# A change to a kernel

A Trainium2 kernel in Tile. Each change is traced through the code before it is run; then its result is given, and at the end why.

## The inputs

From the reference program:

~~~python
kernel_name = 'mk_prb_d2_jaxref_r8_4517a7'
~~~

The reference program's inputs, by name, type and shape:

~~~text
L0_attn_h: float32 [16, 256, 128]
L0_attn_Wqvk: float32 [128, 384]
L0_attn_Wo: float32 [128, 128]
L0_ffn_router_w: float32 [8, 128]
L0_ffn_router_b: float32 [8]
L0_ffn_W: float32 [8, 128, 256]
L0_ffn_V: float32 [8, 128, 256]
L0_ffn_W_out: float32 [8, 256, 128]
L1_attn_Wq: float32 [8, 16, 16]
L1_attn_Wk: float32 [8, 16, 16]
L1_attn_Wv: float32 [8, 16, 16]
L1_attn_W1: float32 [128, 128]
L1_attn_W2: float32 [128, 128]
L1_attn_gn_w: float32 [128]
L1_attn_gn_b: float32 [128]
L1_ffn_Wr: float32 [128, 8]
L1_ffn_br: float32 [8]
L1_ffn_W1: float32 [8, 128, 512]
L1_ffn_b1: float32 [8, 512]
L1_ffn_W2: float32 [8, 512, 128]
L1_ffn_b2: float32 [8, 128]
~~~

## The kernel

This version passes the check below. Parts that the changes do not touch are left out, as marked.

~~~python
import math
from contextlib import ExitStack
from functools import partial
import numpy as np
import concourse.bass as bass
import concourse.tile as tile
from concourse import mybir
from concourse.masks import make_identity
from concourse._compat import with_exitstack
F32 = mybir.dt.float32
BF16 = mybir.dt.bfloat16
I32 = mybir.dt.int32
AF = mybir.ActivationFunctionType
ALU = mybir.AluOpType
AX = mybir.AxisListType
PSUM = bass.MemoryType.PSUM
DRAM = bass.MemoryType.DRAM
P = 128
EPS = 1e-5
NEG = -1.0e30
H0 = 16
E = 8
CAP = 256
NCH = CAP // 128
DH = 256
H1 = 8
FF = 512
NFC = FF // P
TOP_P = 0.8
@with_exitstack
def two_layer_kernel(
    ctx: ExitStack,
# ... lines 33 to 55 left out
):
    nc = tc.nc
    B, S, D = h.shape
    N = B * S
    NT = N // P
    NBLK = NT // 4
    assert S == 2 * P and D == P
    x_dram = h.rearrange("b s d -> (b s) d").rearrange("(t p) d -> p t d", p=P)
    o_dram = out.rearrange("b s d -> (b s) d").rearrange("(t p) d -> p t d", p=P)
    const = ctx.enter_context(tc.tile_pool(name="const", bufs=1))
    xpool = ctx.enter_context(tc.tile_pool(name="xpool", bufs=1))
    w1pool = ctx.enter_context(tc.tile_pool(name="w1pool", bufs=1))
    dram = ctx.enter_context(tc.tile_pool(name="dram", bufs=1, space=DRAM))
    def bc(ap, shape):
        return ap.to_broadcast(list(shape))
    x = xpool.tile([P, NT, D], F32)
    wqvk_sb = w1pool.tile([P, 3 * D], F32)
# ... lines 73 to 76 left out
    ident = const.tile([P, P], F32)
    make_identity(nc, ident)
    ident_bf = const.tile([P, P], BF16)
    nc.vector.tensor_copy(ident_bf, ident)
    ones = const.tile([P, P], F32)
    nc.vector.memset(ones, 1.0)
    before = const.tile([P, P], F32)
    nc.gpsimd.affine_select(
        out=before, in_=ones, compare_op=ALU.is_gt, fill=0.0, base=0, pattern=[[1, P]], channel_multiplier=-1
    )
    cmask = const.tile([P, 4, P], BF16)
    nc.vector.memset(cmask, 0.0)
    nc.gpsimd.affine_select(
        out=cmask, in_=cmask, compare_op=ALU.is_ge, fill=NEG, base=0, pattern=[[0, 4], [-1, P]], channel_multiplier=1
    )
    hm16 = const.tile([P, 2], F32)
    nc.vector.tensor_reduce(hm16, ident.rearrange("p (g j r) -> p j g r", g=4, j=2), AX.XY, ALU.add)
    blk16 = const.tile([P, H1], F32)
    nc.vector.tensor_reduce(blk16, ident.rearrange("p (h r) -> p h r", h=H1), AX.X, ALU.add)
    lower = const.tile([P, E, E], BF16)
    lower_eq = const.tile([P, E, E], BF16)
    for m, cmp in ((lower, ALU.is_gt), (lower_eq, ALU.is_ge)):
        nc.vector.memset(m, 1.0)
        nc.gpsimd.affine_select(
            out=m, in_=m, compare_op=cmp, fill=0.0, base=0, pattern=[[1, E], [-1, E]], channel_multiplier=0
        )
    eid = const.tile([P, E], F32)
    nc.gpsimd.iota(eid, pattern=[[1, E]], base=0, channel_multiplier=0, allow_small_or_imprecise_dtypes=True)
    slots = const.tile([P, CAP], F32)
    nc.gpsimd.iota(slots, pattern=[[1, CAP]], base=0, channel_multiplier=0, allow_small_or_imprecise_dtypes=True)
    slotc = const.tile([P, NCH], F32)
    nc.gpsimd.iota(slotc, pattern=[[P, NCH]], base=0, channel_multiplier=1, allow_small_or_imprecise_dtypes=True)
    tile0 = const.tile([P, 1], F32)
    for j in range(4):
        nc.gpsimd.iota(
            tile0[32 * j : 32 * j + 32],
            pattern=[[0, 1]],
            base=0,
            channel_multiplier=P,
            allow_small_or_imprecise_dtypes=True,
        )
    carry = const.tile([P, E, NT], F32)
    nc.vector.memset(carry, 1.0)
    nc.vector.memset(carry[:, :, 0:1], 0.0)
    WR = D + E
    xtab = dram.tile([N + CAP, WR], F32)
    ytab = dram.tile([N + CAP, D], F32)
    big = ctx.enter_context(tc.tile_pool(name="big", bufs=1))
    wk = ctx.enter_context(tc.tile_pool(name="wk", bufs=2))
    ps = ctx.enter_context(tc.tile_pool(name="ps", bufs=8, space=PSUM))
    def bank(shape, name="sc"):
        return ps.tile(shape, F32, tag="sc", name=name)
    chain = {"on": False}
    class InOrder:
        def __init__(self, engine):
            self.engine = engine
            self.last = None
        def __getattr__(self, name):
            f = getattr(self.engine, name)
            def issue(*args, **kw):
                ins = f(*args, **kw)
                if chain["on"] and self.last is not None:
                    tc.add_manual_dep(
                        ins.ins,
                        self.last.name,
                        mybir.DependencyInfo(mybir.DependencyClass.NoSync, mybir.DependencyReason.DATA),
                        reason="order",
                    )
                self.last = ins.ins if chain["on"] else None
                return ins
            return issue
    pe, dve, act, pool, sp = (InOrder(e) for e in (nc.tensor, nc.vector, nc.scalar, nc.gpsimd, nc.sync))
    def matmul(*args, **kw):
        return pe.matmul(*args, **kw)
    def transpose(*args):
        return pe.transpose(*args)
    def tt(o, a, b, op, eng=None):
        (eng or dve).tensor_tensor(o, a, b, op)
    xnw = big.tile([P, NT, WR], F32, tag="xnw")
    xnT = big.tile([P, N], F32)
    def ln_stats(mv, t, k):
        st = wk.tile([P, 6], F32, tag="lnst", bufs=4, name="st")
        dve.bn_stats(st, x[:, t, :])
        dve.bn_aggr(mv[:, k, :], st)
    def rsqrt_of(o, var):
        n = o.shape[1]
        v = wk.tile([P, 32], F32, tag="nv", name="nv")[:, 0:n]
        z = wk.tile([P, 32], F32, tag="nz", name="nz")[:, 0:n]
        pool.tensor_scalar(v, var, EPS, None, ALU.add)
        pool.tensor_scalar(o.bitcast(I32), v.bitcast(I32), -0.5, 1597463007.0, ALU.mult, ALU.add)
        for _ in range(3):
            tt(z, o, o, ALU.mult, pool)
            tt(z, z, v, ALU.mult, pool)
            pool.tensor_scalar(z, z, -0.5, 1.5, ALU.mult, ALU.add)
            tt(o, o, z, ALU.mult, pool)
    def normalize(o, t, mv, rstd, k):
        dve.tensor_scalar(o, x[:, t, :], mv[:, k, 0:1], rstd[:, k : k + 1], ALU.subtract, ALU.mult)
    mv0 = big.tile([P, NT, 2], F32)
    rstd0 = big.tile([P, NT], F32)
    def transpose0(i):
        pT = bank([P, 4, P], "pT")
        for k in range(4):
            transpose(pT[:, k, :], xnw[:, 4 * i + k, 0:D], ident)
        act.copy(xnT[:, 512 * i : 512 * i + 512], pT.rearrange("p k n -> p (k n)"))
    def inverse0(i):
        ts = slice(4 * i, 4 * i + 4)
        rsqrt_of(rstd0[:, ts], mv0[:, ts, 1])
    def normalize0(i, ks):
        for t in range(4 * i + ks[0], 4 * i + ks[-1] + 1):
            normalize(xnw[:, t, 0:D], t, mv0, rstd0, t)
    wqk = w1pool.tile([P, 2, 2, P], F32)
    pool.memset(wqk, 0.0)
    r32 = w1pool.tile([P, 32], F32)
    dve.tensor_reduce(r32, ident.rearrange("p (j r) -> p r j", j=4), AX.X, ALU.add)
    km = w1pool.tile([P, 2], F32)
    dve.tensor_reduce(km, r32[:, 0:16].rearrange("p (a r) -> p a r", a=2), AX.X, ALU.add)
    qm = w1pool.tile([P, 2], F32)
    dve.tensor_scalar(qm, km, 1.0 / math.sqrt(D), None, ALU.mult)
    kone = r32[:, 16:17]
    spread = w1pool.tile([H0, H0, 8], F32)
    dve.tensor_copy(spread, bc(ident[0:H0, 0:H0].unsqueeze(2), [H0, H0, 8]))
    for i in range(2):
        for t in range(4 * i, 4 * i + 4):
# ... lines 200 to 210 left out
    wo_sb = w1pool.tile([P, D], F32)
    for s in range(2):
        for a in range(2):
            for j in range(4):
                r, hd = 64 * s + 32 * a + 8 * j, 8 * (8 * s + 2 * j + a)
                sp.dma_start(wo_sb[r : r + 8, :], Wo[hd : hd + 8, :])
    rw_sb = w1pool.tile([E, D], F32)
    sp.dma_start(rw_sb, router_w)
    rb_sb = w1pool.tile([P, E], F32)
    sp.dma_start(rb_sb, router_b.partition_broadcast(P))
    zeros = big.tile([P, 4 * D], F32)
    pool.memset(zeros, 0.0)
    sp.dma_start(xtab[N : N + CAP, :].rearrange("(p r) d -> p (r d)", p=P), zeros[:, 0 : 2 * WR])
    WV_sb = big.tile([P, 2, E, DH], F32, tag="WV")
    Wout_sb = big.tile([P, E, DH // P, D], F32)
    def loads0():
        for e in range(0, E, 4):
            es = slice(e, e + 4)
            for k, src in ((0, W), (1, V)):
                for c in range(2):
                    e2 = slice(e + 2 * c, e + 2 * c + 2)
                    sp.dma_start(WV_sb[:, k, e2], src[e2].rearrange("e d f -> d e f"))
                    yield
            for c in range(2):
                e2 = slice(e + 2 * c, e + 2 * c + 2)
                sp.dma_start(Wout_sb[:, e2], W_out[e2].rearrange("e (c p) d -> p e c d", p=P))
                yield
        for q in range(8):
            half = ytab[q * N // 8 : (q + 1) * N // 8, :].rearrange("(p r) d -> p (r d)", p=P)
            sp.dma_start(half, zeros)
            yield
    wst = w1pool.tile([P, 3, 16], F32)
    for i, wsrc in enumerate((Wq, Wk, Wv)):
        sp.dma_start(wst[:, i, :], wsrc.rearrange("h d e -> (h d) e"))
    rW1_sb = w1pool.tile([P, D], F32)
    sp.dma_start(rW1_sb, rW1)
    rW2_sb = w1pool.tile([P, D], F32)
    sp.dma_start(rW2_sb, rW2)
    gnw_sb = w1pool.tile([P, 1], F32)
    sp.dma_start(gnw_sb, gn_w.unsqueeze(1))
    gnb_sb = w1pool.tile([P, 1], F32)
    sp.dma_start(gnb_sb, gn_b.unsqueeze(1))
    wr_sb = w1pool.tile([P, E], F32)
    sp.dma_start(wr_sb, Wr)
    br_sb = w1pool.tile([P, E], F32)
    sp.dma_start(br_sb, br.partition_broadcast(P))
    b1_sb = w1pool.tile([E * NFC, P], F32)
    sp.dma_start(b1_sb, fb1.rearrange("e (c p) -> (e c) p", p=P))
    b2_sb = w1pool.tile([E, D], F32)
    sp.dma_start(b2_sb, fb2)
    vas = [w1pool.tile([P, 2, 8, 32], F32, name=f"va{k}") for k in range(3)]
    for va in vas:
        pool.memset(va, 1.0)
    def project(n):
        cols = slice(S * n, S * n + S)
        kU = wk.tile([P, 2, S], F32, tag="kU", name="kU")
        qM = wk.tile([P, 2, 2, S], F32, tag="qM", name="qM")
# ... lines 268 to 276 left out
    def project_v(n):
        pv = bank([P, 2, P], "pv")
        for t in range(2):
            matmul(
                pv[:, t, :],
                lhsT=xnT[:, S * n + t * P : S * n + t * P + P],
                rhs=wqvk_sb[:, D : 2 * D],
                start=True,
                stop=True,
            )
        va4 = vas[n % 3].rearrange("p k h (d a) -> p (k h) d a", a=4)
        dve.tensor_copy(va4[:, :, :, 0:2], pv.rearrange("p k (h a d) -> p (k h) d a", a=2, d=8))
    def top(ops, u, js, nm):
        kU, qM, _ = ops
        banks = {j: bank([P, 512], "top") for j in js}
        todo = {j: [] for j in js}
        for j in js:
# ... lines 294 to 300 left out
            else:
# ... lines 302 to 304 left out
                for a in range(2):
                    todo[j].append((out[:, a], qM[r, s, a, P:S], kU[r, s, :], False, S))
        def after():
            for j in js:
                if u == 0:
                    o = nm[:, 0].rearrange("p (h j) -> p h j", j=4)[:, :, j]
                    i = banks[j].rearrange("p (a k) -> p a k", k=P)
                else:
                    o = nm[:, 1].rearrange("p (h j) -> p h j", j=4)[:, 2 * u - 2 : 2 * u, j]
                    i = banks[j].rearrange("p (a k) -> p a k", a=2)
                dve.tensor_reduce(o, i, AX.X, ALU.max, negate=True)
        return todo, after
    def top_rows(ops, nm):
        qM = ops[1]
        pm = bank([16, S], "pm")
        for c in range(2):
            transpose(pm[:, c * P : c * P + P], nm[:, c, :], ident)
        mT = wk.tile([16, S], F32, tag="mT", name="mT")
        dve.tensor_copy(mT, pm)
        for s in range(2):
            for a in range(2):
                h0 = 8 * s + 4 * a
                sp.dma_start(qM[16:P:32, s, a, :], mT[h0 : h0 + 4, :])
    def weights(ops, u, js, pts):
        kU, qM, _ = ops
        if u not in pts:
            pts[u] = wk.tile([P, 4, 512], F32, tag="pt1" if u == 0 else "pt0", bufs=1 if u == 0 else 2, name="pt")
        pt = pts[u]
        banks = {j: bank([P, 512], "wts") for j in js}
        todo = {j: [] for j in js}
        for j in js:
# ... lines 336 to 340 left out
            else:
                s = u - 1
                todo[j].append((banks[j], kU[r, s, 0:P], qM[r, s].rearrange("p a k -> p (a k)"), True, 2 * S))
        def after():
            for j in js:
                act.activation(pt[:, j, :], banks[j], AF.Exp)
            diag = pt[:, js[0] : js[0] + 2, :]
            if u == 0:
                diag, m = diag.rearrange("p j (a q) -> p (j a) q", q=P), 8
            else:
                diag, m = diag.rearrange("p j (a q) -> p (j a) q", q=S)[:, :, 0:P], 4
            return pool.affine_select(
                out=diag,
                in_=diag,
                compare_op=ALU.is_ge,
                fill=0.0,
                base=0,
                pattern=[[0, m], [1, P]],
                channel_multiplier=-1,
            )
        return todo, after
    def together(*parts):
        todo = {}
        for t, _ in parts:
            todo.update(t)
        sent = dict.fromkeys(todo, 0)
        while any(todo.values()):
            j = min((k for k in todo if todo[k]), key=lambda k: sent[k])
            out, lhsT, rhs, start, n = todo[j].pop(0)
            matmul(out, lhsT=lhsT, rhs=rhs, start=start, stop=True, skip_group_check=True)
            sent[j] += n
        return [after() for _, after in parts]
    def values(ops, s, pts, num, dd):
# ... lines 374 to 391 left out
        sv = wk.tile([P, 2, S], F32, tag="sv", name="sv")
# ... lines 393 to 397 left out
    def denominators(dd):
        dc = wk.tile([P, 32], F32, tag="dc", name="dc")
        sp.dma_start(dc, dd.rearrange("r (c q) -> (r c) q", q=32))
        yield
        yield
        dr = wk.tile([P, 32], F32, tag="dr", name="dr")
        dve.reciprocal(dr, dc)
        di = dram.tile([H0, S], F32, tag="di", bufs=3, name="di")
        sp.dma_start(di.rearrange("r (c q) -> (r c) q", q=32), dr)
        yield
        yield
        den = wk.tile([H0, S], F32, tag="den", name="den")
        sp.dma_start(den, di)
        held["den"] = den
        yield
    def divide(num, den):
        pd = bank([P, S], "pd")
        matmul(pd, lhsT=spread.rearrange("r g d -> r (g d)"), rhs=den, start=True, stop=True)
        wv = wk.tile([P, S], F32, tag="wv", name="wv")
        tt(wv, num, pd, ALU.mult)
        return wv
    def project_out(n, wv):
        po = bank([P, 2, P], "po")
        for c in range(2):
            matmul(po[:, c, :], lhsT=wv[:, c * P : c * P + P], rhs=wo_sb, start=True, stop=True)
        t = 2 * n
        tt(x[:, t : t + 2, :], po, x[:, t : t + 2, :], ALU.add)
    idx = big.tile([P, E, NCH], I32)
    idx_f = big.tile([P, E, NCH], F32)
    def pairwise(v, tie, nt, tags):
        vj = bc(v.unsqueeze(2), [P, nt, E, E])
        vi = bc(v.unsqueeze(3), [P, nt, E, E])
        g = wk.tile([P, nt, E, E], BF16, tag=tags[0], name="pw_g")
        q = wk.tile([P, nt, E * E], BF16, tag=tags[1], name="pw_q")
        q4 = q.rearrange("p t (i j) -> p t i j", i=E)
        tt(g, vj, vi, ALU.is_gt)
        tt(q4, vj, vi, ALU.is_equal)
        tt(q, q, bc(tie.rearrange("p i j -> p (i j)").unsqueeze(1), [P, nt, E * E]), ALU.mult)
        tt(g, g, q4, ALU.add)
        return g
    rev = const.tile([P, E], F32)
    dve.tensor_scalar(rev, eid, -1.0, float(E), ALU.mult, ALU.add)
    lg = wk.tile([P, NT, E], F32, tag="xn1", bufs=1, name="lg")
    rwT = w1pool.tile([P, E], F32)
    def logits(i):
        plog = bank([P, 4, E], "plog")
        for k in range(4):
            t = 4 * i + k
            matmul(plog[:, k, :], lhsT=xnT[:, t * P : t * P + P], rhs=rwT, start=True, stop=True)
        tt(lg[:, 4 * i : 4 * i + 4, :], plog, bc(rb_sb.unsqueeze(1), [P, 4, E]), ALU.add)
    def load_router():
        prw = bank([P, 512], "prw")
        transpose(prw[:, 0:E], rw_sb, ident[0:E, 0:E])
        dve.tensor_copy(rwT, prw[:, 0:E])
    def choose():
        ra = wk.tile([P, 4, NT, E], F32, tag="qTm", name="ra")
        pick = ra[:, 0:2]
        eq, rest = ra[:, 2], ra[:, 3]
        val = wk.tile([P, 2, NT], F32, tag="rt", bufs=3, name="val")
        src = lg
        for k in range(2):
            dve.tensor_reduce(val[:, k, :], src, AX.X, ALU.max)
            tt(eq, src, bc(val[:, k, :].unsqueeze(2), [P, NT, E]), ALU.is_equal)
            tt(eq, eq, bc(rev.unsqueeze(1), [P, NT, E]), ALU.mult)
            yield
            at_ = wk.tile([P, NT], F32, tag="rt", bufs=3, name="at_")
            dve.tensor_reduce(at_, eq, AX.X, ALU.max)
            tt(pick[:, k], eq, bc(at_.unsqueeze(2), [P, NT, E]), ALU.is_equal)
            if k == 0:
                dve.scalar_tensor_tensor(rest, pick[:, 0], -3.0e38, lg, ALU.mult, ALU.add)
                src = rest
            yield
        asg = wk.tile([P, E, NT], F32, tag="qs", name="asg")
        tt(asg.rearrange("p e t -> p t e"), pick[:, 0], pick[:, 1], ALU.add)
        ed = wk.tile([P, NT], F32, tag="rt", bufs=3, name="ed")
        tt(ed, val[:, 1, :], val[:, 0, :], ALU.subtract)
        act.activation(ed, ed, AF.Exp)
        yield
        w0 = wk.tile([P, NT], F32, tag="rt", bufs=3, name="w0")
        dve.tensor_scalar(w0, ed, 1.0, None, ALU.add)
        dve.reciprocal(w0, w0)
        tt(ed, ed, w0, ALU.mult)
        for k, w in ((0, w0), (1, ed)):
            tt(pick[:, k], pick[:, k], bc(w.unsqueeze(2), [P, NT, E]), ALU.mult)
        yield
        tt(xnw[:, :, D : D + E], pick[:, 0], pick[:, 1], ALU.add)
        table = xtab[0:N, :].rearrange("(t p) d -> p t d", p=P)
        find = search(asg)
        for q in range(8):
            ts = slice(4 * q, 4 * q + 4)
            sp.dma_start(table[:, ts, :], xnw[:, ts, :])
            next(find, None)
            yield
    def search(asg):
        pcnt = bank([P, 2, E * NT], "pcnt")
        asg_f = asg.rearrange("p e t -> p (e t)")
        matmul(pcnt[:, 0, :], lhsT=before, rhs=asg_f, start=True, stop=True)
        matmul(pcnt[:, 1, :], lhsT=ones, rhs=asg_f, start=True, stop=True)
        tot = wk.tile([P, E * NT], F32, tag="qs", name="tot")
        dve.tensor_copy(tot, pcnt[:, 1, :])
        come = wk.tile([P, E * NT], F32, tag="sq", name="come")
        tt(come, pcnt[:, 0, :], asg_f, ALU.add)
        run = wk.tile([P, E, NT], F32, tag="s", name="run")
        run_f = run.rearrange("p e t -> p (e t)")
        dve.tensor_tensor_scan(run_f, carry.rearrange("p e t -> p (e t)"), tot, 0.0, ALU.mult, ALU.add)
        yield
        tt(tot, run_f, tot, ALU.subtract, pool)
        tt(come, come, tot, ALU.add, pool)
        void = wk.tile([P, E, NCH], F32, tag="void", bufs=1, name="void")
        tt(
            void,
            bc(slotc.unsqueeze(1), [P, E, NCH]),
            bc(run[:, :, NT - 1 : NT], [P, E, NCH]),
            ALU.is_ge,
        )
        row = wk.tile([P, NCH], F32, tag="row", bufs=1, name="row")
        dve.tensor_scalar(row, slotc, float(N - (P - 1)), None, ALU.add)
        tt(void, void, bc(row.unsqueeze(1), [P, E, NCH]), ALU.mult)
        yield
        yield
        pcT = bank([P, 512], "pcT")
        for h in range(2):
            transpose(pcT[:, h * P : h * P + P], come[:, h * P : h * P + P], ident)
            matmul(
                pcT[:, 2 * P + h : 2 * P + h + 1],
                lhsT=tot[0:1, h * P : h * P + P],
                rhs=ones[0:1, 0:1],
                start=True,
                stop=True,
                skip_group_check=True,
            )
        by = wk.tile([P, 2, P], F32, tag="sq", name="by")
        dve.tensor_copy(by, pcT[:, 0 : 2 * P].rearrange("p (h k) -> p h k", h=2))
        lim = wk.tile([P, 4], F32, tag="lim", bufs=1, name="lim")
        dve.tensor_copy(lim[:, 0:2], pcT[:, 2 * P : 2 * P + 2])
        within = wk.tile([P, 2, CAP], F32, tag="kT", name="within")
        pool.tensor_copy(lim[:, 2:4], by[:, :, P - 1])
        past = wk.tile([P, 2, CAP], F32, tag="kT", name="past")
        for h in range(2):
            pool.tensor_scalar(within[:, h, :], slots, lim[:, h : h + 1], None, ALU.is_ge)
            pool.tensor_scalar(past[:, h, :], slots, lim[:, 2 + h : 3 + h], None, ALU.is_ge)
        tt(within, within, past, ALU.subtract, pool)
        yield
        for h in range(2):
            pool.tensor_copy(by[:, h, P - 1 : P], tile0)
        held["search"] = within, by, void
        yield
        yield
    def search_expert(e):
        within, by, void = held["search"]
        pw = bank([P, NCH, P], "pw")
        r = slice(32 * (e % 4), 32 * (e % 4) + 32)
        for c in range(NCH):
            matmul(
                pw[:, c, :],
                lhsT=within[r, e // 4, c * P : c * P + P],
                rhs=by[r, e // 4, :],
                start=True,
                stop=True,
            )
        leq = wk.tile([P, NCH, P - 1], BF16, tag="pw_g", name="leq")
        tt(leq, pw[:, :, 0 : P - 1], bc(slotc.unsqueeze(2), [P, NCH, P - 1]), ALU.is_le)
        o = idx_f[:, e, :]
        dve.tensor_reduce(o, leq, AX.X, ALU.add)
        tt(o, o, pw[:, :, P - 1], ALU.add)
        tt(o, o, void[:, e, :], ALU.add, pool)
        pool.tensor_copy(idx[:, e, :], o)
    held = {}
    def gather(e):
        if e == 0:
            held["xk"] = wk.tile([P, 3, NCH, WR], F32, tag="qTm", name="xk")
        xk = held["xk"][:, e % 3]
        for c in range(NCH):
            pool.indirect_dma_start(
                out=xk[:, c, :],
                out_offset=None,
                in_=xtab,
                in_offset=bass.IndirectOffsetOnAxis(ap=idx[:, e, c : c + 1], axis=0),
            )
        held[e] = [xk]
    def expert_a(e):
        xk = held[e][0]
        pxs = bank([P, CAP], "pxs")
        for c in range(NCH):
            transpose(pxs[:, c * P : c * P + P], xk[:, c, 0:D], ident)
        xsT = wk.tile([P, CAP], F32, tag="sq", name="xsT")
        act.copy(xsT, pxs)
        held[e] = [xk, xsT]
    def expert_b(e):
        xsT = held[e].pop()
        pb = bank([P, 2, CAP], "pb")
        pa = bank([P, 2, CAP], "pa")
        for o, w in ((pb, 1), (pa, 0)):
            for f in range(2):
                matmul(o[:, f, :], lhsT=WV_sb[:, w, e, f * P : f * P + P], rhs=xsT, start=True, stop=True)
        sb = wk.tile([P, 2, CAP], F32, tag="kT", name="sb")
        act.activation(sb, pb, AF.Tanh, scale=0.5)
        hT = wk.tile([P, 2, CAP], F32, tag="s", name="ehT")
# ... lines 596 to 598 left out
    def expert_c(e):
        xk, hT = held.pop(e)
        py = bank([P, 2, D], "py")
# ... lines 602 to 610 left out
        ys = wk.tile([P, 2, D], F32, tag="rg", name="ys")
        for c in range(2):
            act.activation(ys[:, c, :], py[:, c, :], AF.Copy, scale=xk[:, c, D + e : D + e + 1])
        held[e] = ys
    def scatter(e, c):
        pool.indirect_dma_start(
            out=ytab,
            out_offset=bass.IndirectOffsetOnAxis(ap=idx[:, e, c : c + 1], axis=0),
            in_=held[e][:, c, :],
            in_offset=None,
            compute_op=ALU.add,
        )
    def experts():
        steps = [search_expert, gather, None, expert_a, expert_b, expert_c]
        steps += [partial(scatter, c=c) for c in range(NCH)]
        for portion in range(2 * E + len(steps) - 2):
            for k in reversed(range(len(steps))):
                e, odd = divmod(portion - k, 2)
                if steps[k] and not odd and 0 <= e < E:
                    steps[k](e)
            yield
    def combine(i):
        pool.dma_start(
            out=x[:, 4 * i : 4 * i + 4, :],
            in_=ytab[512 * i : 512 * i + 512, :].rearrange("(t p) d -> p t d", p=P),
            accum_op=ALU.add,
        )
        yield
# ... lines 639 to 641 left out
    qpow = w1pool.tile([P, P], F32)
    kpow = w1pool.tile([P, P], F32)
    kdec = w1pool.tile([P, H1], F32)
    wqk1 = w1pool.tile([P, 2, H1, 16], F32)
    wtok = w1pool.tile([P, 2 * D + E], F32)
    avg = w1pool.tile([P, H1], F32)
    b1T = w1pool.tile([P, E * NFC], F32)
    vms = [w1pool.tile([P, 2, 4, 4, 16], F32, name=f"vm{k}") for k in range(3)]
    prob = big.tile([P, NT, E], F32)
    gate = big.tile([P, NT, E], F32)
    retd = [dram.tile([P, 512], F32, name=f"retd{i}") for i in range(NBLK)]
    gstd = [dram.tile([H1, 512], F32, name=f"gstd{i}") for i in range(NBLK)]
    def prepare1():
        lrow = w1pool.tile([P, H1], F32)
        for hd in range(H1):
            pool.memset(lrow[:, hd : hd + 1], lng[hd])
        back = w1pool.tile([P, 1], F32)
        pool.iota(back, pattern=[[0, 1]], base=P, channel_multiplier=-1, allow_small_or_imprecise_dtypes=True)
        ahead = wk.tile([P, P], F32, tag="st", name="ahead")
        pool.iota(ahead, pattern=[[1, P]], base=0, channel_multiplier=0, allow_small_or_imprecise_dtypes=True)
        yield
        act.activation(kdec, lrow, AF.Exp, scale=back)
        lmine = w1pool.tile([P, H1], F32)
        tt(lmine, lrow, blk16, ALU.mult)
        lcol = w1pool.tile([P, 2], F32)
# ... lines 667 to 669 left out
        act.activation(qpow, ahead, AF.Exp, scale=lcol[:, 0:1])
        act.activation(kpow, ahead, AF.Exp, scale=lcol[:, 1:2])
        vmean = w1pool.tile([P, 1], F32)
# ... lines 673 to 694 left out
    def stats1(i, mv, ks):
        for k in ks:
            ln_stats(mv, 4 * i + k, k)
    def norm1(i, mv, rstd, xn1, ks):
        for k in ks:
            normalize(xn1[:, k, :], 4 * i + k, mv, rstd, k)
    def transpose1(i, xn1):
        pT = bank([P, 4, P], "pT")
        for k in range(4):
            transpose(pT[:, k, :], xn1[:, k, :], ident)
        act.copy(xnT[:, 512 * i : 512 * i + 512], pT.rearrange("p k n -> p (k n)"))
    def retention_in(i):
        cols = slice(512 * i, 512 * i + 512)
        pq = bank([P, 512], "pq1")
        matmul(pq, lhsT=wqk1[:, 0].rearrange("p h e -> p (h e)"), rhs=xnT[:, cols], start=True, stop=True)
        qTm = wk.tile([P, 2, 512], F32, tag="qTm", name="qTm")
        for a in range(2):
            act.activation(qTm[:, a, :], pq, AF.Copy, scale=hm16[:, a : a + 1])
        pk = bank([P, 512], "pk1")
        matmul(pk, lhsT=wqk1[:, 1].rearrange("p h e -> p (h e)"), rhs=xnT[:, cols], start=True, stop=True)
        kT = wk.tile([P, 4, P], F32, tag="kT", name="kT")
        tt(kT, pk.rearrange("p (c n) -> p c n", c=4), bc(kpow.unsqueeze(1), [P, 4, P]), ALU.mult)
        return qTm, kT.rearrange("p c n -> p (c n)")
    def scores1(n, ops1, s, gs):
        qTm, kT = ops1
        b0 = (n % 2) * S
# ... lines 721 to 727 left out
        part = s[:, gs[0] : gs[-1] + 1].rearrange("p g t a n -> p (g t a) n")
# ... lines 729 to 737 left out
    def tokens(n):
# ... lines 739 to 744 left out
        ks = wk.tile([P, H1, 16], F32, tag="ks", name="ks")
# ... lines 746 to 755 left out
    def state(tok):
        vm, ks = tok
        pst = bank([P, 4, 2, 16], "pst")
        matmul(
            pst, lhsT=ks.rearrange("p h d -> p (h d)"), rhs=vm[:, 0, :, 0:4:3, :], start=True, stop=True
        )
        st = wk.tile([P, H1, 16], F32, tag="st", name="st1")
        tt(st, pst.rearrange("p j a e -> p (j a) e"), bc(blk16.unsqueeze(2), [P, H1, 16]), ALU.mult)
        return vm, st
    def retained(n, ops1, s, tok, rg):
        qTm, _ = ops1
# ... lines 767 to 789 left out
        half = rg[:, (n % 2) * S : (n % 2) * S + S]
# ... lines 791 to 796 left out
        sq = wk.tile([P, S], F32, tag="sq", name="sq")
        act.activation(sq, half, AF.Square)
        return sq
    def variance(n, sq, pvar):
        matmul(pvar[:, (n % 2) * S : (n % 2) * S + S], lhsT=avg, rhs=sq, start=True, stop=True)
    def group_std(i, rg, pvar):
        sp.dma_start(retd[i], rg)
        v8 = wk.tile([H1, 512], F32, tag="v8", bufs=1, name="v8")
        act.copy(v8, pvar)
        dv = dram.tile([H1, 512], F32, tag="dv", bufs=2, name="dv")
# ... lines 807 to 809 left out
        vc = wk.tile([P, 32], F32, tag="vc", name="vc")
# ... lines 811 to 813 left out
        vr = wk.tile([P, 32], F32, tag="vr", name="vr")
# ... lines 815 to 817 left out
    def gates(i):
        p = prob[:, 4 * i : 4 * i + 4, :]
        red = wk.tile([P, 4], F32, tag="red", name="red")
        dve.tensor_reduce(red, p, AX.X, ALU.max)
        tt(p, p, bc(red.unsqueeze(2), [P, 4, E]), ALU.subtract)
        act.activation(p, p, AF.Exp)
        yield
        dve.tensor_reduce(red, p, AX.X, ALU.add)
        dve.reciprocal(red, red)
        tt(p, p, bc(red.unsqueeze(2), [P, 4, E]), ALU.mult)
        g = pairwise(p, lower_eq, 4, ("pw_g", "pw_q"))
        yield
        cnt = wk.tile([P, 4, E], F32, tag="cnt", name="cnt")
        gp = wk.tile([P, 4, E, E], F32, tag="gp", bufs=1, name="gp")
        tt(gp, g, bc(p.unsqueeze(2), [P, 4, E, E]), ALU.mult, pool)
        dve.tensor_reduce(cnt, g, AX.X, ALU.add)
        dve.tensor_scalar(cnt, cnt, 1.5, None, ALU.is_lt)
        yield
        cum = wk.tile([P, 4, E], F32, tag="cum", name="cum")
        dve.tensor_reduce(cum, gp, AX.X, ALU.add)
        dve.tensor_scalar(cum, cum, TOP_P, None, ALU.is_lt)
        tt(cum, cum, cnt, ALU.max)
        tt(gate[:, 4 * i : 4 * i + 4, :], p, cum, ALU.mult)
        yield
    def layer1(i):
        mv = wk.tile([P, 4, 2], F32, tag="mv1", name="mv1")
        stats1(i, mv, (0, 1))
        yield
        stats1(i, mv, (2, 3))
        rstd = wk.tile([P, 4], F32, tag="rstd1", name="rstd1")
        rsqrt_of(rstd, mv[:, :, 1])
        yield
        yield
        yield
        xn1 = wk.tile([P, 4, D], F32, tag="xn1", bufs=1, name="xn1")
        norm1(i, mv, rstd, xn1, (0, 1))
        yield
        norm1(i, mv, rstd, xn1, (2, 3))
        yield
        transpose1(i, xn1)
        yield
        ops1 = retention_in(i)
        rg = wk.tile([P, 512], F32, tag="rg", name="rg")
        yield
        s0 = wk.tile([P, 4, 2, 2, P], F32, tag="s", name="s")
        tok0 = tokens(2 * i)
        scores1(2 * i, ops1, s0, (0, 1))
        yield
        tok0 = state(tok0)
        scores1(2 * i, ops1, s0, (2, 3))
        yield
        s1 = wk.tile([P, 4, 2, 2, P], F32, tag="s", name="s")
        tok1 = tokens(2 * i + 1)
        scores1(2 * i + 1, ops1, s1, (0, 1))
        yield
        tok1 = state(tok1)
        scores1(2 * i + 1, ops1, s1, (2, 3))
        yield
        sq0 = retained(2 * i, ops1, s0, tok0, rg)
        yield
        pvar = bank([H1, 512], "pvar")
        sq1 = retained(2 * i + 1, ops1, s1, tok1, rg)
        yield
        variance(2 * i, sq0, pvar)
        variance(2 * i + 1, sq1, pvar)
        yield
        later = group_std(i, rg, pvar), gates(i)
        while later:
            later = [g for g in later if next(g, later) is not later]
            yield
    def norms0():
        for i in range(2, NBLK + 4):
            for half in range(2):
                if i < NBLK:
                    for t in (4 * i + 2 * half, 4 * i + 2 * half + 1):
                        ln_stats(mv0, t, t)
                    if half == 1:
                        inverse0(i)
                if 2 <= i - 2 < NBLK:
                    normalize0(i - 2, (2 * half, 2 * half + 1))
                if half == 0 and 2 <= i - 3 < NBLK:
                    transpose0(i - 3)
                if half == 1 and 2 <= i - 3 < NBLK:
                    logits(i - 3)
                if i == 2 and half == 1:
                    load_router()
                if i == 3:
                    logits(half)
                yield
    def load1():
        for q in range(E):
            sp.dma_start(fW1_sb[:, q, :], fW1[q])
            yield
            sp.dma_start(fW2_sb[:, q, :, :], fW2[q].rearrange("(c p) d -> p c d", p=P))
            yield
    NF = 8
    def after(portion, *gens):
        return [portion, [g for g in gens]]
    beside = [after(0, loads0()), after(0, norms0(), choose(), experts()), after(22, prepare1())]
    starts = [max(58 + 10 * i, (2 * i + 2) * NF + 3) for i in range(NBLK)]
    beside += [after(starts[i], combine(i)) for i in range(NBLK)]
    beside += [after(starts[i] + 4, layer1(i)) for i in range(NBLK - 1)]
    at = {"portion": 0}
    def fill():
        for start, gens in beside:
            while gens and start <= at["portion"]:
                try:
                    next(gens[0])
                    break
                except StopIteration:
                    gens.pop(0)
        at["portion"] += 1
    ops = {}
# ... lines 931 to 934 left out
    maxima[0] = wk.tile([P, 2, 16], F32, tag="nm", name="nm")
# ... lines 936 to 940 left out
    fW1_sb = fW2_sb = None
    for n in range(B):
        pts = {}
        num = wk.tile([P, S], F32, tag="num", name="num")
        dd = dram.tile([H0, S], F32, tag="dd", bufs=3, name="dd")
        if n + 1 < B:
            maxima[n + 1] = wk.tile([P, 2, 16], F32, tag="nm", name="nm")
        sums = denominators(prev[1]) if prev is not None else iter(())
        for u in range(3):
            for js, others in (((0, 1), (2, 3)), ((2, 3), (0, 1))):
# ... lines 951 to 953 left out
                together(*parts)
                next(sums, None)
                fill()
                if n + 1 == B:
# ... lines 958 to 964 left out
        values(ops[n], 0, pts, num, dd)
        if prev is not None:
            wv = divide(prev[0], held["den"])
        values(ops[n], 1, pts, num, dd)
        fill()
        if prev is not None:
            project_out(n - 1, wv)
        prev = num, dd
        fill()
        if n == 8:
            fW1_sb = big.tile([P, E, FF], F32, tag="WV", name="fW1_sb")
            fW2_sb = big.tile([P, E, NFC, D], F32, tag="xnw", name="fW2_sb")
            beside.append(after(0, load1()))
    def gated(i):
        cols = slice(512 * i, 512 * i + 512)
        xb = x[:, 4 * i : 4 * i + 4, :]
        rb = wk.tile([P, 512], F32, tag="rg", name="rb")
        sp.dma_start(rb, retd[i])
        gs = wk.tile([P, 512], F32, tag="gs", bufs=2, name="gs")
        for hd in range(H1):
            sp.dma_start(gs[16 * hd : 16 * hd + 16, :], gstd[i][hd].partition_broadcast(16))
        yield
        pg = bank([P, 512], "pg")
        matmul(pg, lhsT=rW1_sb, rhs=xnT[:, cols], start=True, stop=True)
        si = wk.tile([P, 512], F32, tag="kU", name="si")
        act.activation(si, pg, AF.Tanh, scale=0.5)
        dve.scalar_tensor_tensor(si, si, 1.0, pg, ALU.add, ALU.mult)
        rT = wk.tile([P, 512], F32, tag="qM", name="rT")
        dve.scalar_tensor_tensor(rT, rb, gnw_sb, gs, ALU.mult, ALU.mult)
        dve.tensor_scalar(rT, rT, gnb_sb, None, ALU.add)
        dve.scalar_tensor_tensor(rT, si, 0.5, rT, ALU.mult, ALU.add)
        pgt = bank([E, 4, P], "pgt")
        for k in range(4):
            transpose(pgt[:, k, :], gate[:, 4 * i + k, :], ident)
        gT = wk.tile([E, 4, P], F32, tag="sv", name="gT")
        act.copy(gT, pgt)
        yield
        po = bank([P, 4, P], "po1")
        for k in range(4):
            matmul(po[:, k, :], lhsT=rT[:, k * P : k * P + P], rhs=rW2_sb, start=True, stop=False)
            matmul(po[:, k, :], lhsT=gT[:, k, :], rhs=b2_sb, start=False, stop=True)
        tt(xb, po, xb, ALU.add)
    def dense(i, e):
        cols = slice(512 * i, 512 * i + 512)
        hT = wk.tile([P, NFC, 512], F32, tag="pt0", name="hT")
        for f in range(NFC):
            ph = bank([P, 512], "ph")
            matmul(ph, lhsT=fW1_sb[:, e, f * P : f * P + P], rhs=xnT[:, cols], start=True, stop=True)
            bias = b1T[:, e * NFC + f : e * NFC + f + 1]
            if f % 4 == 3:
                dve.tensor_scalar(hT[:, f, :], ph, bias, 0.0, ALU.add, ALU.max)
            else:
                act.activation(hT[:, f, :], ph, AF.Relu, bias=bias)
        py = bank([P, 4, P], "py1")
        for k in range(4):
            for f in range(NFC):
                matmul(
                    py[:, k, :],
                    lhsT=hT[:, f, k * P : k * P + P],
                    rhs=fW2_sb[:, e, f, :],
                    start=(f == 0),
                    stop=(f == NFC - 1),
                )
        for k in range(4):
            t = 4 * i + k
            dve.scalar_tensor_tensor(
                x[:, t, :], py[:, k, :], gate[:, t, e : e + 1], x[:, t, :], ALU.mult, ALU.add
            )
    def ffn():
        for i in range(NBLK):
            yield from gated(i)
            for e in range(E):
                dense(i, e)
                yield
            sp.dma_start(o_dram[:, 4 * i : 4 * i + 4, :], x[:, 4 * i : 4 * i + 4, :])
    def last():
        yield from denominators(prev[1])
        wv = divide(prev[0], held["den"])
        yield
        project_out(B - 1, wv)
        yield
        yield from layer1(NBLK - 1)
    beside.append(after(0, last()))
    rest = ffn()
    while any(gens for _, gens in beside):
        fill()
        next(rest)
    chain["on"] = False
    for _ in rest:
        pass
_INS = [
    "L0_attn_h",
    "L0_attn_Wqvk",
# ... lines 1058 to 1077 left out
_OUTS = [((16, 256, 128), "float32")]
def kernel(**inputs):
# ... lines 1080 to 1083 left out
    for name in _INS:
        a = np.ascontiguousarray(inputs[name])
        arrays[f"in_{name}_dram"] = a
        args.append(
            nc.dram_tensor(f"in_{name}_dram", a.shape, mybir.dt.from_np(a.dtype), kind="ExternalInput").ap()
        )
    for i, (shape, dtype) in enumerate(_OUTS):
        dt = mybir.dt.from_np(np.dtype(dtype))
        args.append(nc.dram_tensor(f"out_{i}_dram", shape, dt, kind="ExternalOutput").ap())
# ... lines 1093 to 1098 left out
~~~

## The check

Each version is built for the chip and then run in the instruction-level simulator with its race detector on. The run must end, and the outputs must be finite and agree with the reference within bounds. A version can fail by a data race, a semaphore race, a deadlock, NaN or inf, wrong values, a read of memory that it has not written, or a refusal by the build. The simulator fills memory that was never written with NaN and refuses most reads of bytes that still belong to an earlier tile. Tile gives a tile its slot at its first write; tiles of one tag take their slots in the order in which the code first writes them, while other ready work may be reordered; a deadlock over slots is found when the kernel is built.

## Change 1, to the kernel above

~~~diff
--- before.py
+++ after.py
@@ -26,6 +26,8 @@
 H1 = 8
 FF = 512
 NFC = FF // P
+FEW = 512
+NFEW = FEW // P
 TOP_P = 0.8
 @with_exitstack
 def two_layer_kernel(
@@ -102,10 +104,10 @@
         )
     eid = const.tile([P, E], F32)
     nc.gpsimd.iota(eid, pattern=[[1, E]], base=0, channel_multiplier=0, allow_small_or_imprecise_dtypes=True)
-    slots = const.tile([P, CAP], F32)
-    nc.gpsimd.iota(slots, pattern=[[1, CAP]], base=0, channel_multiplier=0, allow_small_or_imprecise_dtypes=True)
-    slotc = const.tile([P, NCH], F32)
-    nc.gpsimd.iota(slotc, pattern=[[P, NCH]], base=0, channel_multiplier=1, allow_small_or_imprecise_dtypes=True)
+    slots = const.tile([P, FEW], F32)
+    nc.gpsimd.iota(slots, pattern=[[1, FEW]], base=0, channel_multiplier=0, allow_small_or_imprecise_dtypes=True)
+    slotc = const.tile([P, NFEW], F32)
+    nc.gpsimd.iota(slotc, pattern=[[P, NFEW]], base=0, channel_multiplier=1, allow_small_or_imprecise_dtypes=True)
     tile0 = const.tile([P, 1], F32)
     for j in range(4):
         nc.gpsimd.iota(
@@ -119,8 +121,9 @@
     nc.vector.memset(carry, 1.0)
     nc.vector.memset(carry[:, :, 0:1], 0.0)
     WR = D + E
-    xtab = dram.tile([N + CAP, WR], F32)
+    xtab = dram.tile([N + FEW, WR], F32)
     ytab = dram.tile([N + CAP, D], F32)
+    acc = dram.tile([N + FEW, D], F32)
     big = ctx.enter_context(tc.tile_pool(name="big", bufs=1))
     wk = ctx.enter_context(tc.tile_pool(name="wk", bufs=2))
     ps = ctx.enter_context(tc.tile_pool(name="ps", bufs=8, space=PSUM))
@@ -218,11 +221,14 @@
     sp.dma_start(rw_sb, router_w)
     rb_sb = w1pool.tile([P, E], F32)
     sp.dma_start(rb_sb, router_b.partition_broadcast(P))
-    zeros = big.tile([P, 4 * D], F32)
+    zeros = big.tile([P, NFEW, WR], F32)
     pool.memset(zeros, 0.0)
-    sp.dma_start(xtab[N : N + CAP, :].rearrange("(p r) d -> p (r d)", p=P), zeros[:, 0 : 2 * WR])
+    sp.dma_start(xtab[N : N + FEW, :].rearrange("(p r) d -> p r d", p=P), zeros)
     WV_sb = big.tile([P, 2, E, DH], F32, tag="WV")
     Wout_sb = big.tile([P, E, DH // P, D], F32)
+    def zero(table, q):
+        part = table[q * N // 8 : (q + 1) * N // 8, :].rearrange("(p r) d -> p r d", p=P)
+        sp.dma_start(part, zeros[:, :, 0:D])
     def loads0():
         for e in range(0, E, 4):
             es = slice(e, e + 4)
@@ -236,8 +242,7 @@
                 sp.dma_start(Wout_sb[:, e2], W_out[e2].rearrange("e (c p) d -> p e c d", p=P))
                 yield
         for q in range(8):
-            half = ytab[q * N // 8 : (q + 1) * N // 8, :].rearrange("(p r) d -> p (r d)", p=P)
-            sp.dma_start(half, zeros)
+            zero(ytab, q)
             yield
     wst = w1pool.tile([P, 3, 16], F32)
     for i, wsrc in enumerate((Wq, Wk, Wv)):
@@ -423,7 +428,7 @@
         t = 2 * n
         tt(x[:, t : t + 2, :], po, x[:, t : t + 2, :], ALU.add)
     idx = big.tile([P, E, NCH], I32)
-    idx_f = big.tile([P, E, NCH], F32)
+    idx1 = big.tile([P, E, NFEW], I32)
     def pairwise(v, tie, nt, tags):
         vj = bc(v.unsqueeze(2), [P, nt, E, E])
         vi = bc(v.unsqueeze(3), [P, nt, E, E])
@@ -482,13 +487,13 @@
         yield
         tt(xnw[:, :, D : D + E], pick[:, 0], pick[:, 1], ALU.add)
         table = xtab[0:N, :].rearrange("(t p) d -> p t d", p=P)
-        find = search(asg)
+        find = search(asg, NCH)
         for q in range(8):
             ts = slice(4 * q, 4 * q + 4)
             sp.dma_start(table[:, ts, :], xnw[:, ts, :])
             next(find, None)
             yield
-    def search(asg):
+    def search(asg, nch):
         pcnt = bank([P, 2, E * NT], "pcnt")
         asg_f = asg.rearrange("p e t -> p (e t)")
         matmul(pcnt[:, 0, :], lhsT=before, rhs=asg_f, start=True, stop=True)
@@ -503,16 +508,13 @@
         yield
         tt(tot, run_f, tot, ALU.subtract, pool)
         tt(come, come, tot, ALU.add, pool)
-        void = wk.tile([P, E, NCH], F32, tag="void", bufs=1, name="void")
-        tt(
-            void,
-            bc(slotc.unsqueeze(1), [P, E, NCH]),
-            bc(run[:, :, NT - 1 : NT], [P, E, NCH]),
-            ALU.is_ge,
-        )
-        row = wk.tile([P, NCH], F32, tag="row", bufs=1, name="row")
-        dve.tensor_scalar(row, slotc, float(N - (P - 1)), None, ALU.add)
-        tt(void, void, bc(row.unsqueeze(1), [P, E, NCH]), ALU.mult)
+        slot_no = bc(slotc[:, 0:nch].unsqueeze(1), [P, E, nch])
+        void = wk.tile([P, E, nch], F32, tag="void", bufs=1, name="void")
+        tt(void, slot_no, bc(run[:, :, NT - 1 : NT], [P, E, nch]), ALU.is_ge)
+        row = wk.tile([P, nch], F32, tag="row", bufs=1, name="row")
+        dve.tensor_scalar(row, slotc[:, 0:nch], float(N - (P - 1)), None, ALU.add)
+        tt(void, void, bc(row.unsqueeze(1), [P, E, nch]), ALU.mult)
+        held["run"] = run
         yield
         yield
         pcT = bank([P, 512], "pcT")
@@ -530,12 +532,13 @@
         dve.tensor_copy(by, pcT[:, 0 : 2 * P].rearrange("p (h k) -> p h k", h=2))
         lim = wk.tile([P, 4], F32, tag="lim", bufs=1, name="lim")
         dve.tensor_copy(lim[:, 0:2], pcT[:, 2 * P : 2 * P + 2])
-        within = wk.tile([P, 2, CAP], F32, tag="kT", name="within")
+        tag, slot = "kT" if nch == NCH else "qTm", slots[:, 0 : nch * P]
+        within = wk.tile([P, 2, nch * P], F32, tag=tag, name="within")
         pool.tensor_copy(lim[:, 2:4], by[:, :, P - 1])
-        past = wk.tile([P, 2, CAP], F32, tag="kT", name="past")
+        past = wk.tile([P, 2, nch * P], F32, tag=tag, name="past")
         for h in range(2):
-            pool.tensor_scalar(within[:, h, :], slots, lim[:, h : h + 1], None, ALU.is_ge)
-            pool.tensor_scalar(past[:, h, :], slots, lim[:, 2 + h : 3 + h], None, ALU.is_ge)
+            pool.tensor_scalar(within[:, h, :], slot, lim[:, h : h + 1], None, ALU.is_ge)
+            pool.tensor_scalar(past[:, h, :], slot, lim[:, 2 + h : 3 + h], None, ALU.is_ge)
         tt(within, within, past, ALU.subtract, pool)
         yield
         for h in range(2):
@@ -543,11 +546,11 @@
         held["search"] = within, by, void
         yield
         yield
-    def search_expert(e):
+    def search_expert(e, nch=NCH, idx=idx):
         within, by, void = held["search"]
-        pw = bank([P, NCH, P], "pw")
+        pw = bank([P, nch, P], "pw")
         r = slice(32 * (e % 4), 32 * (e % 4) + 32)
-        for c in range(NCH):
+        for c in range(nch):
             matmul(
                 pw[:, c, :],
                 lhsT=within[r, e // 4, c * P : c * P + P],
@@ -555,14 +558,15 @@
                 start=True,
                 stop=True,
             )
-        leq = wk.tile([P, NCH, P - 1], BF16, tag="pw_g", name="leq")
-        tt(leq, pw[:, :, 0 : P - 1], bc(slotc.unsqueeze(2), [P, NCH, P - 1]), ALU.is_le)
-        o = idx_f[:, e, :]
+        leq = wk.tile([P, nch, P - 1], BF16, tag="gp" if nch > NCH else "pw_g", bufs=1 if nch > NCH else 2, name="leq")
+        tt(leq, pw[:, :, 0 : P - 1], bc(slotc[:, 0:nch].unsqueeze(2), [P, nch, P - 1]), ALU.is_le)
+        o = wk.tile([P, nch], F32, tag="slot", name="slot")
         dve.tensor_reduce(o, leq, AX.X, ALU.add)
         tt(o, o, pw[:, :, P - 1], ALU.add)
         tt(o, o, void[:, e, :], ALU.add, pool)
         pool.tensor_copy(idx[:, e, :], o)
     held = {}
+    done = set()
     def gather(e):
         if e == 0:
             held["xk"] = wk.tile([P, 3, NCH, WR], F32, tag="qTm", name="xk")
@@ -838,6 +842,8 @@
         dve.tensor_scalar(cum, cum, TOP_P, None, ALU.is_lt)
         tt(cum, cum, cnt, ALU.max)
         tt(gate[:, 4 * i : 4 * i + 4, :], p, cum, ALU.mult)
+        rows = xtab[512 * i : 512 * i + 512, :].rearrange("(t p) d -> p t d", p=P)
+        sp.dma_start(rows[:, :, D:WR], gate[:, 4 * i : 4 * i + 4, :])
         yield
     def layer1(i):
         mv = wk.tile([P, 4, 2], F32, tag="mv1", name="mv1")
@@ -853,6 +859,8 @@
         norm1(i, mv, rstd, xn1, (0, 1))
         yield
         norm1(i, mv, rstd, xn1, (2, 3))
+        rows = xtab[512 * i : 512 * i + 512, :].rearrange("(t p) d -> p t d", p=P)
+        sp.dma_start(rows[:, :, 0:D], xn1)
         yield
         transpose1(i, xn1)
         yield
@@ -885,6 +893,7 @@
         while later:
             later = [g for g in later if next(g, later) is not later]
             yield
+        done.add(i)
     def norms0():
         for i in range(2, NBLK + 4):
             for half in range(2):
@@ -909,6 +918,8 @@
             sp.dma_start(fW1_sb[:, q, :], fW1[q])
             yield
             sp.dma_start(fW2_sb[:, q, :, :], fW2[q].rearrange("(c p) d -> p c d", p=P))
+            yield
+            zero(acc, q)
             yield
     NF = 8
     def after(portion, *gens):
@@ -976,14 +987,14 @@
             fW2_sb = big.tile([P, E, NFC, D], F32, tag="xnw", name="fW2_sb")
             beside.append(after(0, load1()))
     def gated(i):
-        cols = slice(512 * i, 512 * i + 512)
-        xb = x[:, 4 * i : 4 * i + 4, :]
         rb = wk.tile([P, 512], F32, tag="rg", name="rb")
         sp.dma_start(rb, retd[i])
         gs = wk.tile([P, 512], F32, tag="gs", bufs=2, name="gs")
         for hd in range(H1):
             sp.dma_start(gs[16 * hd : 16 * hd + 16, :], gstd[i][hd].partition_broadcast(16))
         yield
+        cols = slice(512 * i, 512 * i + 512)
+        xb = x[:, 4 * i : 4 * i + 4, :]
         pg = bank([P, 512], "pg")
         matmul(pg, lhsT=rW1_sb, rhs=xnT[:, cols], start=True, stop=True)
         si = wk.tile([P, 512], F32, tag="kU", name="si")
@@ -1004,12 +1015,12 @@
             matmul(po[:, k, :], lhsT=rT[:, k * P : k * P + P], rhs=rW2_sb, start=True, stop=False)
             matmul(po[:, k, :], lhsT=gT[:, k, :], rhs=b2_sb, start=False, stop=True)
         tt(xb, po, xb, ALU.add)
-    def dense(i, e):
-        cols = slice(512 * i, 512 * i + 512)
+        yield
+    def expert(e, xT):
         hT = wk.tile([P, NFC, 512], F32, tag="pt0", name="hT")
         for f in range(NFC):
             ph = bank([P, 512], "ph")
-            matmul(ph, lhsT=fW1_sb[:, e, f * P : f * P + P], rhs=xnT[:, cols], start=True, stop=True)
+            matmul(ph, lhsT=fW1_sb[:, e, f * P : f * P + P], rhs=xT, start=True, stop=True)
             bias = b1T[:, e * NFC + f : e * NFC + f + 1]
             if f % 4 == 3:
                 dve.tensor_scalar(hT[:, f, :], ph, bias, 0.0, ALU.add, ALU.max)
@@ -1025,18 +1036,49 @@
                     start=(f == 0),
                     stop=(f == NFC - 1),
                 )
+        return py
+    def dense(i, e):
+        py = expert(e, xnT[:, 512 * i : 512 * i + 512])
         for k in range(4):
             t = 4 * i + k
             dve.scalar_tensor_tensor(
                 x[:, t, :], py[:, k, :], gate[:, t, e : e + 1], x[:, t, :], ALU.mult, ALU.add
             )
-    def ffn():
-        for i in range(NBLK):
-            yield from gated(i)
-            for e in range(E):
-                dense(i, e)
-                yield
-            sp.dma_start(o_dram[:, 4 * i : 4 * i + 4, :], x[:, 4 * i : 4 * i + 4, :])
+    def gather1(e):
+        xc = wk.tile([P, NFEW, WR], F32, tag="s", name="xc")
+        for c in range(NFEW):
+            pool.indirect_dma_start(
+                out=xc[:, c, :],
+                out_offset=None,
+                in_=xtab,
+                in_offset=bass.IndirectOffsetOnAxis(ap=idx1[:, e, c : c + 1], axis=0),
+            )
+        return xc
+    def gathered(e, xc):
+        pT = bank([P, NFEW, P], "pT")
+        for c in range(NFEW):
+            transpose(pT[:, c, :], xc[:, c, 0:D], ident)
+        xcT = wk.tile([P, FEW], F32, tag="kU", name="xcT")
+        act.copy(xcT, pT.rearrange("p k n -> p (k n)"))
+        py = expert(e, xcT)
+        ys = wk.tile([P, NFEW, D], F32, tag="rg", name="ys1")
+        for c in range(NFEW):
+            act.activation(ys[:, c, :], py[:, c, :], AF.Copy, scale=xc[:, c, D + e : D + e + 1])
+            pool.indirect_dma_start(
+                out=acc,
+                out_offset=bass.IndirectOffsetOnAxis(ap=idx1[:, e, c : c + 1], axis=0),
+                in_=ys[:, c, :],
+                in_offset=None,
+                compute_op=ALU.add,
+            )
+    def add_gathered(i):
+        pool.dma_start(
+            out=x[:, 4 * i : 4 * i + 4, :],
+            in_=acc[512 * i : 512 * i + 512, :].rearrange("(t p) d -> p t d", p=P),
+            accum_op=ALU.add,
+        )
+    def store(i):
+        sp.dma_start(o_dram[:, 4 * i : 4 * i + 4, :], x[:, 4 * i : 4 * i + 4, :])
     def last():
         yield from denominators(prev[1])
         wv = divide(prev[0], held["den"])
@@ -1044,14 +1086,60 @@
         project_out(B - 1, wv)
         yield
         yield from layer1(NBLK - 1)
+        asg = wk.tile([P, E, NT], F32, tag="qs", name="asg1")
+        dve.tensor_scalar(asg.rearrange("p e t -> p t e"), gate, 0.0, None, ALU.is_gt)
+        for _ in search(asg, NFEW):
+            if "run" in held:
+                dve.tensor_copy(counts, held.pop("run")[0:1, :, NT - 1])
+            yield
+        for e in range(E - 1):
+            search_expert(e, NFEW, idx1)
+            yield
+    def whole(i):
+        dense(i, E - 1)
+        yield
+    def beside_last():
+        todo = [(i, gated(i)) for i in range(NBLK)] + [(i, whole(i)) for i in range(NBLK)]
+        active = []
+        while todo or active:
+            for item in [t for t in todo if t[0] in done][: 2 - len(active)]:
+                todo.remove(item)
+                active.append(item[1])
+            if active:
+                g = active.pop(0)
+                if next(g, held) is held:
+                    continue
+                active.append(g)
+            yield
+    counts = big.tile([1, E], I32)
+    held.pop("run")
     beside.append(after(0, last()))
-    rest = ffn()
+    other = beside_last()
     while any(gens for _, gens in beside):
         fill()
-        next(rest)
+        next(other, None)
+    for _ in other:
+        pass
     chain["on"] = False
-    for _ in rest:
-        pass
+    few = [nc.values_load(counts[0:1, e : e + 1], min_val=0, max_val=N) for e in range(E - 1)]
+    xc = {e: gather1(e) for e in range(2)}
+    for e in range(E - 1):
+        with tc.If(few[e] > FEW) as many:
+            if e == E - 2:
+                for i in range(NBLK):
+                    add_gathered(i)
+            for i in range(NBLK):
+                dense(i, e)
+                if e == E - 2:
+                    store(i)
+        with many.Else():
+            gathered(e, xc.pop(e))
+            if e == E - 2:
+                for i in range(NBLK):
+                    add_gathered(i)
+                    store(i)
+        if e + 2 < E - 1:
+            xc[e + 2] = gather1(e + 2)
 _INS = [
     "L0_attn_h",
     "L0_attn_Wqvk",
~~~

### Trace

1. Hunks in order.
 - Constants: FEW=512, NFEW=4.
 - `slots` becomes [P,512], `slotc` becomes [P,4].
 - `xtab` grows to N+512 rows; new DRAM tile `acc` [N+512, D].
 - `zeros` becomes [P,4,136]; `zero(table, q)` replaces the ytab loop body.
 - `idx_f` goes, `idx1` [P,8,4] I32 comes.
 - `search` takes `nch`, sets `held["run"]`, and picks tag "kT" or "qTm".
 - `search_expert` takes `nch` and `idx`; `leq` uses tag "gp" or "pw_g"; `o` moves to tag "slot".
 - `gates` writes xtab columns D:WR, `layer1` writes columns 0:D, `done.add(i)` is added.
 - `load1` also zeroes `acc`.
 - `gated` gets a final yield; `dense` is split into `expert` and an add.
 - New: `gather1`, `gathered`, `add_gathered`, `store`, `whole`, `beside_last`, `counts`, and a tail of `tc.If` blocks.

2. Sizes. B=16, S=256, so N=4096, NT=32, NBLK=8. `xtab[N : N + FEW, :]` with p=128 gives r=4, matching zeros [P,4,136]. `zero` covers 512 rows, r=4, from `zeros[:, :, 0:D]`; eight calls cover rows 0 to 4095. The shapes agree.

3. Slot search with nch=4. `pw` is [P,4,128] fp32, 2048 bytes, exactly one bank. `within` is 4096 bytes, as the tag's `ra` and `qTm` already are. `leq` takes 4*127*2=1016 bytes; `gp` is 1024. For a slot at or past the count, `within` is 0 in every row, so `pw` is 0, the `is_le` count is 127, and the result is 127+(N-127)+slot = N+slot, at most N+511, inside both xtab and acc. A filled slot gets 128*t plus the count in the tile. Indices hold at slots 0, 255 and 511.

4. Does layer 1 overwrite xtab while layer 0 still gathers? norms0 takes 20 portions, choose 14, experts 22, so the last gather is traced near portion 55. layer1(0) starts at 62. The writes follow in trace order, and the tile dependency tracking orders WAR on `xtab`. Zero rows at N and up are not touched again. Each expert reads row columns 0:D from `xn1`, the same values that `transpose1` puts into `xnT`, and column D+e from `gate`.

5. Does `acc` get read unwritten? Rows 0 to 4095 are zeroed in load1, traced from about portion 72 to 96, before any scatter. Rows N and up are not zeroed, yet void slots scatter there with `compute_op=ALU.add`, so NaN is added to there. `add_gathered` reads only `acc[512 * i : 512 * i + 512, :]`, at most row 4095. The NaN cannot reach x. ytab has the same layout, its tail rows unzeroed too; whether layer 0 has void slots depends on inputs not printed, so a complaint about the accumulate's own read remains a small residual risk.

6. Is `counts` written from the right `run`? Layer 0 leaves `held["run"]`; `held.pop("run")` removes it before `last` starts. In the second search the first yield precedes the assignment, the second follows it, and then `counts` is copied from `run[0:1, :, NT - 1]`, [1,8], fp32 to int32 on VectorE. run's final column is the inclusive total per expert. `values_load` comes after that.

7. layer1(6) starts at 122 and needs some 22 to 25 steps, ending before about 147; layer1(7), inside `last`, starts at 141 and ends later. `asg1` follows its `yield from`. The read also depends on every gate tile write through the `gate` tile.

8. Slots with two `gated` generators, while `chain["on"]` may force engine order (the line that sets it is left out). Main loop: 134 portions. At 134 done is {0..5}. g0 writes rb0 at 134, g1 rb1 at 135; rb0 is read at 136, rb1 at 137. rg5's last read, `sp.dma_start(retd[i], rg)`, is step 16 of layer1(5), portion 127. `gs` has two slots for two users; `rT` and `gT` live from step 2 to step 3, two at a time in tags of two slots.

9. First pair again: layer1(6) step 13 writes rg6 at 134; g0 writes rb0 at 134; g1 wants rb1 at 135. Three tiles of "rg", two slots. Is that a cycle? rb1's DMA on SP waits for rb0's last read, the VectorE op forming `rT` at 136, or rg6's store at 137, which sits behind rb1 on SP. rb0's read needs rb0 and gs0, issued on SP at 134, ahead of rb1. Between, layer1(6) steps 14 and 15 and the denominators in `last` run: retained, variance and a reciprocal, none of whose printed lines wait for an SP transfer after rb1. So rb0 frees and SP moves on. It is a stall, not a cycle; retained is partly left out.

10. Later pairs: g2, g3 at 140 and 141; g4, g5 at 146 and 147; g6 near 152, with layer1(6) done; rg7 at 153, with rb6 live. That is two tiles. gated(7) comes only after `done.add(7)`. `whole(i)` uses hT in "pt0" within a step; its x update is ordered against gated(i)'s by the x tile, and the additions commute apart from rounding.

11. Does `beside_last` end? With nothing active and nothing done it yields; after the `while any` loop all eight are in `done`, so `for _ in other` drains whatever is left of the 16 generators. The sentinel `held` is never yielded.

12. Tags in `last`: asg1 and tot use two "qs"; come and by two "sq", after sq0 and sq1 were consumed; run takes one "s"; within and past take the two "qTm". `void` grows to 128 bytes under its tag. come is transposed before by is written. No third tile is demanded.

13. The tail. chain is off. xc0 and xc1 take the two "s" slots (2176 of 8192 bytes); gather1(2) waits for the reads of xc0 in the Else block. Seven experts use idx1[0..6], which `search_expert` writes for e in 0..6; expert 7 is done by `whole`. In the If path `dense` adds all tokens and `gathered` does not run, so no double count. At e=6 both paths run `add_gathered` before each `store`. Scatters into `acc` have distinct rows within one DMA, and between DMAs the `acc` tile makes the later one wait; the Trainium skill's DMA page asks for exactly such a completion wait between accumulates to the same bytes.

14. Operands. Indirect DMAs and accumulate go through gpsimd, as the skill's DMA page requires; no PSUM operand reaches GpSimd: `tt(o, o, void..., pool)` uses SBUF, and the PSUM add before it is on VectorE. The transposes into `pT` and the ScalarE `scale` column are [P,1]. SBUF growth is about 1.5 KiB; the total cannot be formed.

15. Weighing. No fault found. The riskiest new access is the accumulating scatter to the unzeroed tail of `acc`, closed for the outputs by `acc[512 * i : 512 * i + 512, :]`. Next are the crowded "rg" tag, closed by rb0's read not depending on rb1, and the control-flow tail. The forecast is a pass, with a slot deadlock as the main alternative.

Verdict before the run: it passes the check (chance of passing: 70 in 100).

### Result

The version passed the check. It also gave the right result on a Trainium2 chip.

## Why change 1 passed

A near version read memory that it had not written, or went out of bounds:

~~~text
RuntimeError: Attempt to read data for sbuf tensor gate_292 (id: 77) accessed memory that's uninitialized
~~~

From that version to this one:

~~~diff
--- before.py
+++ after.py
@@ -567,4 +567,5 @@
         pool.tensor_copy(idx[:, e, :], o)
     held = {}
+    done = set()
     def gather(e):
         if e == 0:
@@ -893,4 +894,5 @@
             later = [g for g in later if next(g, later) is not later]
             yield
+        done.add(i)
     def norms0():
         for i in range(2, NBLK + 4):
@@ -985,17 +987,11 @@
             fW2_sb = big.tile([P, E, NFC, D], F32, tag="xnw", name="fW2_sb")
             beside.append(after(0, load1()))
-    def gated():
-        ready = {}
-        for i in range(NBLK + 1):
-            if i < NBLK:
-                rb = wk.tile([P, 512], F32, tag="rg", name="rb")
-                sp.dma_start(rb, retd[i])
-                gs = wk.tile([P, 512], F32, tag="gs", bufs=2, name="gs")
-                for hd in range(H1):
-                    sp.dma_start(gs[16 * hd : 16 * hd + 16, :], gstd[i][hd].partition_broadcast(16))
-                ready[i] = rb, gs
-            if i > 0:
-                yield from gated_part(i - 1, *ready.pop(i - 1))
-    def gated_part(i, rb, gs):
+    def gated(i):
+        rb = wk.tile([P, 512], F32, tag="rg", name="rb")
+        sp.dma_start(rb, retd[i])
+        gs = wk.tile([P, 512], F32, tag="gs", bufs=2, name="gs")
+        for hd in range(H1):
+            sp.dma_start(gs[16 * hd : 16 * hd + 16, :], gstd[i][hd].partition_broadcast(16))
+        yield
         cols = slice(512 * i, 512 * i + 512)
         xb = x[:, 4 * i : 4 * i + 4, :]
@@ -1100,22 +1096,28 @@
             search_expert(e, NFEW, idx1)
             yield
+    def whole(i):
+        dense(i, E - 1)
+        yield
     def beside_last():
-        for i in range(NBLK):
-            dense(i, E - 1)
+        todo = [(i, gated(i)) for i in range(NBLK)] + [(i, whole(i)) for i in range(NBLK)]
+        active = []
+        while todo or active:
+            for item in [t for t in todo if t[0] in done][: 2 - len(active)]:
+                todo.remove(item)
+                active.append(item[1])
+            if active:
+                g = active.pop(0)
+                if next(g, held) is held:
+                    continue
+                active.append(g)
             yield
     counts = big.tile([1, E], I32)
     held.pop("run")
-    end = last()
-    beside.append(after(0, end))
-    first, second = gated(), beside_last()
-    n = 0
+    beside.append(after(0, last()))
+    other = beside_last()
     while any(gens for _, gens in beside):
         fill()
-        if next(first if n < 2 * NBLK - 4 else second, held) is held:
-            next(first, None)
-        n += 1
-    for _ in second:
-        pass
-    for _ in first:
+        next(other, None)
+    for _ in other:
         pass
     chain["on"] = False
~~~

Every read of `gate` for a block must be written down after that block's `gates(i)` has stored it. The riskiest reader is `dense(i, E - 1)`, traced beside the still unfinished `layer1(7)`. Two lines protect it. `done.add(i)` stands after the loop that drains `gates(i)`, and `beside_last` takes only items with `t[0] in done`, so neither `gated(7)` nor `whole(7)` can start early.

The near version went by a count. It switched to `beside_last` once `n < 2 * NBLK - 4` failed, that is at n=12, portion 146, and traced one `dense(i, E - 1)` per portion, so block 7 came at 153. There `layer1(7)` starts at 141, creates `gates(7)` in its sixteenth step at 156 and writes `gate` at 159. Tile orders a read only behind writes already traced, so this read saw nothing to wait for. The message names `gate_292` and uninitialized memory but no block. By these counts only block 7 is read before its write: by `dense(7, E - 1)` at 153, and again by `gated_part` for block 7 at 156. The deciding rule, that a write must be traced before its read, comes from the code and the message together.

The `gate` read in `asg1` is safe because it follows `yield from layer1(NBLK - 1)`. The passing run also shows that the "rg" slots do not deadlock.

The trace in hindsight. The reasons cover the real risk only in part. Step 10's "gated(7) comes only after `done.add(7)`" is the deciding fact, but step 15 ranked the tail of `acc` and the "rg" tag above it, and for `whole(7)` no step tied its `gate` read to `done`. Step 7 treated only `asg1`.

At least two statements are off, without changing a conclusion. Step 4 puts the last gather near portion 55; `experts` starts at 34, so `gather(7)` is traced at 49, and 55 is the last scatter. Step 14 calls the transposes into `pT` [P,1]; each is [P,P], and only the `scale` column is [P,1]. The recounts of 134 portions, 122, 134, 141 and 153 agree.

Steps 8 and 9 rest on left-out lines: where `chain["on"]` is set, and `retained`. The pass settles step 9's doubt, since the build found no slot deadlock. It also shows that step 5's unzeroed tail raised no complaint on these inputs; whether void slots occurred there is not shown.

To carry over. When a change interleaves generators that share a tile, compare the portion at which each block's reader is traced with the portion of its writer, last block first. Prefer a guard set after the writer over a step count.
